# A change to a kernel

A Trainium2 kernel in raw Bass. Each change is traced through the code before it is run; then its result is given, and at the end why.

## The inputs

From the reference program:

~~~python
kernel_name = 'mk_conv_seq_d1_conv_nhwc256_r4_7c1208'
~~~

The reference program's inputs, by name, type and shape:

~~~text
x: float32 [32, 56, 56, 64]
L0_conv_norm1_w: float32 [64]
L0_conv_norm1_b: float32 [64]
L0_conv_qkv_w: float32 [192, 64]
L0_conv_proj_w: float32 [64, 64]
L0_conv_proj_b: float32 [64]
L0_conv_cpb_w1: float32 [128, 2]
L0_conv_cpb_b1: float32 [128]
L0_conv_cpb_w2: float32 [8, 128]
L0_conv_h_times: float32 []
L0_conv_pow_para: float32 []
L0_conv_ws_scalar: float32 []
L0_conv_ws_scalar2: float32 []
L0_conv_norm2_w: float32 [64]
L0_conv_norm2_b: float32 [64]
L0_conv_fc1_w: float32 [256, 64]
L0_conv_fc1_b: float32 [256]
L0_conv_fc2_w: float32 [64, 256]
L0_conv_fc2_b: float32 [64]
~~~

## The kernel

This version passes the check below.

~~~python
from contextlib import ExitStack
import numpy as np
import concourse.bass as bass
from concourse import mybir
F32 = mybir.dt.float32
F16 = mybir.dt.float16
ACT = mybir.ActivationFunctionType
ALU = mybir.AluOpType
AX_X = mybir.AxisListType.X
WIN = 7
N = WIN * WIN
SHIFT = 3
HEADS = 8
D = 8
C = HEADS * D
HID = 4 * C
PAIRS = 4
W0 = 64
R = W0 + N
RM = R + 8
T = PAIRS * 2 * N
UP = 2 * PAIRS
UT = 2 * T
HT = UT // 2
HK = HEADS * N
SPAN = 2 * WIN - 1
KEYS = N - 1
BIAS = 2 * KEYS
HALF = KEYS // 2
VC = 2 * D + 2
EPS = 1e-5
U = 8
NVEC = 23 + SPAN
NWT = 768
RING = 4
LAG = 4
FIRST = 7
def swin_block(nc, x, c_vec, c_weights, c_projb, c_keys, c_diag, c_shift, out):
    NSB = x.shape[0]
    ctx = ExitStack()
    with ctx:
        def sb(name, shape, dt=F32):
            return ctx.enter_context(nc.sbuf_tensor(name, shape, dt))
        def ps(name, shape):
            return ctx.enter_context(nc.psum_tensor(name, shape, F32))
        def sem(name):
            return ctx.enter_context(nc.semaphore(name))
        vec = sb("vec", [128, NVEC])
        weights = sb("weights", [128, NWT])
        diag = sb("diag", [RM, 2 * 4, N], F16)
        shiftw = sb("shiftw", [RM, 4, 3, N], F16)
        projb = sb("projb", [R, C])
        n1w, n1b, n2w, n2b, fc2b, lopart, cpbb1 = (vec[:, n:n + 1] for n in range(7))
        b1 = vec[:, 7:9]
        cpbw1 = vec[:, 9:11]
        cpbw2 = vec[:, 11:11 + HEADS]
        scal = vec[:, 19:23]
        line = vec[:, 23:23 + SPAN]
        ident = weights[:, 0:128]
        wqk = weights[:, 128:256]
        wproj = weights[:, 256:320]
        w1 = weights[:, 320:576]
        wv = weights[:, 576:640].rearrange("c (e f) -> c e f", e=2)
        w2 = weights[:, 640:768].rearrange("k (a c) -> k a c", a=2)
        st = sb("st", [128, 12, 4])
        tab = sb("tab", [128, 8, SPAN])
        sides = sb("sides", [128, 2, SPAN])
        hidden = sb("hidden", [128, SPAN, SPAN])
        first = sb("first", [W0 + HEADS, N])
        heads = sb("heads", [W0 + HEADS, HALF, N])
        mhalf = sb("mhalf", [R, UP])
        bias_t = sb("bias_t", [BIAS, HEADS, N])
        bias_hi = sb("bias_hi", [BIAS, HEADS, N], F16)
        bias_rows = sb("bias_rows", [BIAS, HEADS, N], F16)
        xin = [sb(f"xin{r}", [R, UP, C]) for r in range(RING)]
        xres = [sb(f"xres{r}", [R, UP, C]) for r in range(RING)]
        sum1 = sb("sum1", [R, UP])
        y0 = sb("y0", [R, UP, C])
        sq1 = sb("sq1", [R, UP, C])
        ss1 = sb("ss1", [R, UP])
        veps1 = sb("veps1", [R, UP])
        rstd1 = sb("rstd1", [R, UP])
        y1 = sb("y1", [R, UP, C])
        yT = sb("yT", [2 * C, UT // 2])
        hl = sb("hl", [128, 2, 2, 2, T // 2], F16)
        qp = [[sb(f"qp{n}{b}", [128, HEADS, T], F16) for b in range(2)] for n in range(2)]
        kp = [[sb(f"kp{n}{b}", [128, HEADS, T], F16) for b in range(2)] for n in range(2)]
        vx = [sb(f"vx{r}", [R, 16, 4, VC]) for r in range(RING)]
        nm = [sb(f"nm{n}", [RM, 2 * 4], F16) for n in range(LAG)]
        nmd = [sb(f"nmd{n}", [RM, 2 * 4, N], F16) for n in range(LAG)]
        pT = [sb(f"pT{n}", [R, 2, 4, N]) for n in range(LAG)]
        rec = sb("rec", [R, 4 * PAIRS, 2])
        on = sb("on", [R, UP, C])
        oT = sb("oT", [2 * C, 4, R])
        sum2 = sb("sum2", [R, UP])
        z0 = sb("z0", [R, UP, C])
        sq2 = sb("sq2", [R, UP, C])
        ss2 = sb("ss2", [R, UP])
        veps2 = sb("veps2", [R, UP])
        rstd2 = sb("rstd2", [R, UP])
        z1 = sb("z1", [R, UP, C])
        zT = sb("zT", [2 * C, UT // 2])
        gl = sb("gl", [128, 2, 2, UT // 2])
        mT = sb("mT", [2 * C, UP, W0])
        res = [sb(f"res{r}", [R, UP * C]) for r in range(2)]
        parts = nc.dram_tensor("parts", [RING, 2, 2, 2, D, HEADS, T], F16, kind="Internal").ap()
        spread = nc.dram_tensor("spread", [HEADS, KEYS, N], F32, kind="Internal").ap()
        S = ps("S", [128, 512])
        ST = ps("ST", [128, 2, 512])
        O = ps("O", [128, 512])
        M = ps("M", [128, 4, 512])
        c_vec_in = sem("c_vec_in")
        c_weights_in = sem("c_weights_in")
        c_const_in = sem("c_const_in")
        c_keys_in = [[sem(f"c_keys_in{n}{b}") for b in range(2)] for n in range(2)]
        c_zero = sem("c_zero")
        c_blank = sem("c_blank")
        c_values = sem("c_values")
        c_chain = sem("c_chain")
        c_scaled = sem("c_scaled")
        c_act = sem("c_act")
        c_pool = sem("c_pool")
        c_tb = sem("c_tb")
        c_heads = sem("c_heads")
        c_spread = sem("c_spread")
        c_rows_in = sem("c_rows_in")
        c_bias = sem("c_bias")
        c_q = [[sem(f"c_q{n}{b}") for b in range(2)] for n in range(2)]
        s_x = [sem(f"s_x{r}") for r in range(RING)]
        s_sum1 = sem("s_sum1")
        s_y0 = sem("s_y0")
        s_sq1 = sem("s_sq1")
        s_ss1 = sem("s_ss1")
        s_ve1 = sem("s_ve1")
        s_rs1 = sem("s_rs1")
        s_y1 = sem("s_y1")
        s_xres = sem("s_xres")
        s_yTp = sem("s_yTp")
        s_yT = sem("s_yT")
        s_qk = sem("s_qk")
        s_hi = sem("s_hi")
        s_lo = sem("s_lo")
        s_parts = [sem(f"s_parts{b}") for b in range(2)]
        s_q = [[sem(f"s_q{n}{b}") for b in range(2)] for n in range(2)]
        s_vp = sem("s_vp")
        s_vx = sem("s_vx")
        s_sc = sem("s_sc")
        s_nm = sem("s_nm")
        s_nmd = sem("s_nmd")
        s_sh = sem("s_sh")
        s_e = sem("s_e")
        s_pv = sem("s_pv")
        s_rec = sem("s_rec")
        s_on = sem("s_on")
        s_oTp = sem("s_oTp")
        s_oT = sem("s_oT")
        s_pj = sem("s_pj")
        s_att = sem("s_att")
        s_sum2 = sem("s_sum2")
        s_z0 = sem("s_z0")
        s_sq2 = sem("s_sq2")
        s_ss2 = sem("s_ss2")
        s_ve2 = sem("s_ve2")
        s_rs2 = sem("s_rs2")
        s_z1 = sem("s_z1")
        s_zTp = sem("s_zTp")
        s_zT = sem("s_zT")
        s_f = sem("s_f")
        s_g = sem("s_g")
        s_m = sem("s_m")
        s_mT = sem("s_mT")
        s_mo = sem("s_mo")
        s_res = sem("s_res")
        s_out = [sem(f"s_out{r}") for r in range(2)]
        ZEROED = RING + 2
        BLANK = 3
        VALUES = 3 * RING
        C_EXP, C_BASE, C_HID = 2, 10, 19
        def on_chip(u):
            return not isinstance(u, int) or 0 <= u < NSB
        def later(u, k=1):
            return not isinstance(u, int) or u >= k
        def rounds(eng, body):
            for i in range(-3, FIRST):
                body(i, i % 4)
            last = FIRST + 4 * ((NSB - 3 - FIRST) // 4)
            with eng.Fori(FIRST, last - 3, 4) as i:
                for t in range(4):
                    body(i + t, (FIRST + t) % 4)
            for i in range(last, NSB + 4):
                body(i, i % 4)
        def at_unit(i, k, back):
            return i + (k - back) // U, (k - back) % U
        def loaded(u, r):
            return 8 * u + 32 - 8 * (r % RING)
        block = ctx.enter_context(nc.Block())
        @block.sync
        def _(sp):
            sp.dma_start(vec[:], c_vec).then_inc(c_vec_in, 16)
            def held(value):
                return value if isinstance(value, int) else sp.snap(value)
            def load(u, r):
                src, used = [x[u, w] for w in range(2)], held(u - RING + 1)
                if later(u, RING):
                    sp.wait_ge(s_xres, used)
                else:
                    sp.wait_ge(c_zero, u + 1)
                for w in range(2):
                    sp.dma_start(xin[r % RING][W0 * w:W0 * w + N], src[w]).then_inc(s_x[r % RING], 16)
            def store(u, r):
                dst, made = [out[u, w] for w in range(2)], held(u + 1)
                sp.wait_ge(s_res, made)
                for w in range(2):
                    sp.dma_start(dst[w], res[r % 2][W0 * w:W0 * w + N].rearrange("n (a c) -> n a c", c=C)
                                 ).then_inc(s_out[r % 2], 16)
            def write_parts(u, r):
                sp.wait_ge(s_lo, u + 1)
                for b in range(2):
                    for qk in range(2):
                        sp.dma_start(parts[r % RING, b, qk].rearrange("s d h t -> (d h) s t"),
                                     hl[C * qk:C * qk + C, :, b].rearrange("m s a t -> m s (a t)")).then_inc(s_parts[b], 16)
            def load_weights():
                sp.dma_start(weights[:], c_weights).then_inc(c_weights_in, 16)
            def load_constants():
                for dst, src in ((diag, c_diag), (shiftw, c_shift), (projb, c_projb)):
                    sp.dma_start(dst[:], src).then_inc(c_const_in, 16)
            def load_keys(n):
                for b in range(2):
                    sp.dma_start(kp[n][b][0:BIAS], c_keys).then_inc(c_keys_in[n][b], 16)
            def spread_bias():
                sp.wait_ge(c_heads, 3)
                for half in range(2):
                    sp.dma_start(spread[:, HALF * half:HALF * half + HALF], heads[W0 * half:W0 * half + HEADS]
                                 ).then_inc(c_spread, 16)
                sp.wait_ge(c_spread, 32)
                for half in range(2):
                    sp.dma_start(bias_t[KEYS * half:KEYS * half + KEYS], spread.rearrange("h k q -> k h q")
                                 ).then_inc(c_rows_in, 16)
            def read_parts(u, r, b):
                if b == 0 and later(u, 2):
                    sp.wait_ge(s_sh, U * u - U)
                sp.wait_ge(s_parts[b], 32 * u + 32)
                q, k, landed = qp[r % 2][b], kp[r % 2][b], s_q[r % 2][b]
                both = [parts[r % RING, b, qk].rearrange("s d h t -> (s d) h t") for qk in range(2)]
                sp.dma_start(q[BIAS:BIAS + 2 * D], both[0]).then_inc(landed, 16)
                sp.dma_start(k[BIAS:BIAS + 2 * D], both[1]).then_inc(landed, 16)
                sp.dma_start(q[BIAS + 2 * D:BIAS + 4 * D], both[0]).then_inc(landed, 16)
                sp.dma_start(k[BIAS + 2 * D:BIAS + 3 * D], parts[r % RING, b, 1, 1]).then_inc(landed, 16)
                sp.dma_start(k[BIAS + 3 * D:BIAS + 4 * D], parts[r % RING, b, 1, 0]).then_inc(landed, 16)
            def body(i, m):
                a, n, g = i + 1, i + 3, i - 4
                if on_chip(n):
                    load(n, m + 3)
                if isinstance(i, int) and i == -3:
                    load_weights()
                if isinstance(i, int) and i == -2:
                    load_constants()
                    load_keys(0)
                    spread_bias()
                if on_chip(g):
                    store(g, m)
                if on_chip(a):
                    write_parts(a, m + 1)
                    read_parts(a, m + 1, 0)
                    read_parts(a, m + 1, 1)
                if isinstance(i, int) and i == -1:
                    load_keys(1)
            rounds(sp, body)
            for r in range(2):
                sp.wait_ge(s_out[r], 16 * NSB)
        @block.gpsimd
        def _(pool):
            for r in range(RING):
                nc.gpsimd.memset(xin[r][:], 0.0).then_inc(c_zero, 1)
            nc.gpsimd.memset(mhalf[:], -0.5).then_inc(c_zero, 1)
            nc.gpsimd.memset(mT[:], 0.0).then_inc(c_zero, 1)
            def power_of_distance():
                pool.wait_ge(c_chain, C_BASE)
                nc.gpsimd.tensor_tensor(tab[:, 3, :], tab[:, 2, :], tab[:, 7, :], ALU.pow).then_inc(c_pool, 1)
            def blank_values(r):
                nc.gpsimd.memset(vx[r][:], 0.0).then_inc(c_values, 1)
                pool.wait_ge(c_values, 3 * r + 1)
                nc.gpsimd.memset(vx[r][0:N, :, :, 2 * D:2 * D + 1], 1.0).then_inc(c_values, 1)
                nc.gpsimd.memset(vx[r][W0:W0 + N, :, :, 2 * D + 1:2 * D + 2], 1.0).then_inc(c_values, 1)
                pool.wait_ge(c_values, 3 * r + 3)
            pool.wait_ge(c_zero, ZEROED)
            blank_values(0)
            blank_values(1)
            power_of_distance()
            def shift_rows(u, j):
                g = U * u + j
                pool.wait_ge(s_nm, g + 1)
                if later(u) or j >= LAG:
                    pool.wait_ge(s_sh, g + 1 - LAG)
                nc.gpsimd.tensor_tensor(nmd[j % LAG][:], diag[:], nm[j % LAG][:].unsqueeze(2).broadcast_to([RM, 2 * 4, N]),
                                        ALU.mult).then_inc(s_nmd, 1)
            def ln1_rstd(u):
                pool.wait_ge(s_ve1, u + 1)
                if later(u):
                    pool.wait_ge(s_y1, u)
                nc.gpsimd.tensor_tensor(rstd1[:], veps1[:], mhalf[:], ALU.pow).then_inc(s_rs1, 1)
            def ln1_rows(u):
                pool.wait_ge(s_rs1, u + 1)
                if later(u):
                    pool.wait_ge(s_yTp, u)
                nc.gpsimd.tensor_tensor(y1[:], y0[:], rstd1[:].unsqueeze(2).broadcast_to([R, UP, C]),
                                        ALU.mult).then_inc(s_y1, 1)
            def keep_residual(u, r):
                pool.wait_ge(s_x[r % RING], loaded(u, r))
                if later(u, RING):
                    pool.wait_ge(s_res, u - RING + 1)
                nc.gpsimd.tensor_tensor(xres[r % RING][:], xin[r % RING][:], projb[:].unsqueeze(1).broadcast_to([R, UP, C]),
                                        ALU.add).then_inc(s_xres, 1)
            def ln2_rstd(u):
                pool.wait_ge(s_ve2, u + 1)
                if later(u):
                    pool.wait_ge(s_z1, u)
                nc.gpsimd.tensor_tensor(rstd2[:], veps2[:], mhalf[:], ALU.pow).then_inc(s_rs2, 1)
            def ln2_rows(u):
                pool.wait_ge(s_rs2, u + 1)
                if later(u):
                    pool.wait_ge(s_zTp, u)
                nc.gpsimd.tensor_tensor(z1[:], z0[:], rstd2[:].unsqueeze(2).broadcast_to([R, UP, C]),
                                        ALU.mult).then_inc(s_z1, 1)
            def body(i, m):
                f, n, d = i + 2, i + 3, i - 2
                if isinstance(i, int) and i == 0:
                    blank_values(2)
                    blank_values(3)
                    pool.wait_ge(c_const_in, 48)
                for k in range(U):
                    if k == 0 and on_chip(i):
                        keep_residual(i, m)
                    if on_chip(i):
                        shift_rows(i, k)
                    if k == 1 and on_chip(f):
                        ln1_rows(f)
                    if k == 4 and on_chip(d):
                        ln2_rstd(d)
                        ln2_rows(d)
                    if k == 7 and on_chip(n):
                        ln1_rstd(n)
            rounds(pool, body)
        @block.scalar
        def _(act):
            act.wait_ge(c_vec_in, 16)
            act.wait_ge(c_chain, C_EXP)
            nc.scalar.activation(st[:, 1, :], st[:, 0, :], ACT.Exp, scale=-1.0).then_inc(c_act, 1)
            act.wait_ge(c_act, 1)
            nc.scalar.activation(st[:, 2, 0:3], st[:, 1, 0:3], ACT.Ln, bias=1.0).then_inc(c_act, 1)
            def place_bias(n, b):
                act.wait_ge(c_bias, 1)
                nc.scalar.activation(qp[n][b][0:BIAS].rearrange("p h (w q) -> p h w q", q=N),
                                     bias_rows[:].unsqueeze(2).broadcast_to([BIAS, HEADS, 8, N]), ACT.Copy).then_inc(c_q[n][b], 1)
            def square1(u):
                act.wait_ge(s_y0, u + 1)
                if later(u):
                    act.wait_ge(s_ss1, u)
                nc.scalar.activation(sq1[:], y0[:], ACT.Square).then_inc(s_sq1, 1)
            def high_parts(u):
                act.wait_ge(s_qk, u + 1)
                if later(u):
                    for b in range(2):
                        act.wait_ge(s_parts[b], 32 * u)
                nc.scalar.activation(hl[:, 0].rearrange("m b a t -> m a b t"),
                                     M[:, 0:2, 0:HT].rearrange("m a (b t) -> m a b t", b=2), ACT.Copy).then_inc(s_hi, 1)
            def place_v(u, r):
                act.wait_ge(s_vp, u + 1)
                if not later(u, RING):
                    act.wait_ge(c_values, 3 * u + 3)
                dst = vx[r % RING][:].rearrange("n s h f -> n (s h) f")
                for e in range(2):
                    rows = slice(W0 * e, W0 * e + N)
                    nc.scalar.activation(dst[rows, :, D * e:D * e + D].rearrange("n (a s) d -> n a s d", a=2),
                                         M[rows, 2:4, 0:256].rearrange("n a (s d) -> n a s d", d=D),
                                         ACT.Copy).then_inc(s_vx, 1)
            def exp(u, j):
                g = U * u + j
                act.wait_ge(s_sh, g + 1)
                if later(u) or j >= LAG:
                    act.wait_ge(s_pv, g + 1 - LAG)
                nc.scalar.activation(pT[j % LAG][:].rearrange("k w h q -> k (w h q)"), ST[0:R, j % 2, 0:HK],
                                     ACT.Exp).then_inc(s_e, 1)
            def evac_oT(u):
                act.wait_ge(s_oTp, u + 1)
                if later(u):
                    act.wait_ge(s_pj, u)
                nc.scalar.activation(oT[:], M[:, 3, :].rearrange("c (p r) -> c p r", p=4)[:, :, 0:R], ACT.Copy).then_inc(s_oT, 1)
            def square2(u):
                act.wait_ge(s_z0, u + 1)
                if later(u):
                    act.wait_ge(s_ss2, u)
                nc.scalar.activation(sq2[:], z0[:], ACT.Square).then_inc(s_sq2, 1)
            def gelu(u, c):
                act.wait_ge(s_f, 2 * u + 1 + c)
                if c == 0 and later(u):
                    act.wait_ge(s_m, u)
                nc.scalar.activation(gl[:, c], M[:, 2 * c:2 * c + 2, 0:HT], ACT.Gelu,
                                     bias=b1[:, c:c + 1]).then_inc(s_g, 1)
            def evac_m(u):
                act.wait_ge(s_m, u + 1)
                if later(u):
                    act.wait_ge(s_mo, u)
                nc.scalar.activation(mT[:, :, 0:N], M[:, 2, 0:HT].rearrange("c (w n) -> c w n", n=N),
                                     ACT.Identity, bias=fc2b[:, 0:1]).then_inc(s_mT, 1)
            def body(i, m):
                a, n, c, d, e = i + 1, i + 3, i - 1, i - 2, i - 3
                if isinstance(i, int) and i == 0:
                    place_bias(0, 1)
                    act.wait_ge(c_zero, ZEROED)
                for k in range(U):
                    if isinstance(i, int) and i == 0 and k in (5, 7):
                        place_bias(1, k // 7)
                    if k == 0 and on_chip(a):
                        high_parts(a)
                    if k == 1 and on_chip(a):
                        place_v(a, m + 1)
                    u, j = at_unit(i, k, 2)
                    if on_chip(u):
                        exp(u, j)
                    if k == 0 and on_chip(d):
                        square2(d)
                    if k == 2 and on_chip(e):
                        gelu(e, 0)
                        gelu(e, 1)
                    if k == 3 and on_chip(n):
                        square1(n)
                    if k == 4 and on_chip(c):
                        evac_oT(c)
                    if k == 5 and on_chip(e):
                        evac_m(e)
            rounds(act, body)
        @block.vector
        def _(dve):
            steps = [0]
            def then(ins):
                steps[0] += 1
                ins.then_inc(c_chain, 1)
                dve.wait_ge(c_chain, steps[0])
            V = nc.vector
            V.memset(S[:], -1.0).then_inc(c_blank, 1)
            V.memset(ST[:], 0.0).then_inc(c_blank, 1)
            V.memset(O[:], 1.0).then_inc(c_blank, 1)
            dve.wait_ge(c_vec_in, 16)
            then(V.scalar_tensor_tensor(st[:, 0, 0:3], scal[:, 0:3], -1.0, scal[:, 0:3], ALU.mult, ALU.max))
            then(V.tensor_scalar(st[:, 0, 3:4], scal[:, 3:4], 1.0, None, ALU.mult))
            then(V.tensor_scalar(st[:, 3, 0:3], scal[:, 0:3], 0.0, None, ALU.max))
            dve.wait_ge(c_act, 1)
            then(V.tensor_scalar(st[:, 4, 0:1], st[:, 1, 3:4], 1.0, None, ALU.add))
            then(V.reciprocal(st[:, 5, 0:1], st[:, 4, 0:1]))
            then(V.tensor_scalar(tab[:, 7, :], line, 0.0, st[:, 5, 0:1], ALU.mult, ALU.add))
            dve.wait_ge(c_act, 2)
            then(V.tensor_tensor(st[:, 6, 0:3], st[:, 3, 0:3], st[:, 2, 0:3], ALU.add))
            then(V.tensor_scalar(tab[:, 0, :], line, st[:, 6, 0:1], None, ALU.mult))
            then(V.scalar_tensor_tensor(tab[:, 1, :], tab[:, 0, :], -1.0, tab[:, 0, :], ALU.mult, ALU.max))
            then(V.tensor_scalar(tab[:, 2, :], tab[:, 1, :], st[:, 6, 1:2], 1e-6, ALU.mult, ALU.add))
            then(V.reciprocal(st[:, 7, 0:1], st[:, 6, 2:3]))
            then(V.tensor_scalar(tab[:, 4, :], tab[:, 0, :], 0.0, None, ALU.is_lt))
            then(V.tensor_scalar(tab[:, 5, :], tab[:, 0, :], 0.0, None, ALU.is_gt))
            then(V.tensor_tensor(tab[:, 6, :], tab[:, 5, :], tab[:, 4, :], ALU.subtract))
            dve.wait_ge(c_pool, 1)
            then(V.scalar_tensor_tensor(tab[:, 1, :], tab[:, 3, :], st[:, 7, 0:1], tab[:, 6, :], ALU.mult, ALU.mult))
            then(V.tensor_scalar(sides[:, 0, :], tab[:, 1, :], cpbw1[:, 0:1], None, ALU.mult))
            then(V.tensor_scalar(sides[:, 1, :], tab[:, 1, :], cpbw1[:, 1:2], cpbb1, ALU.mult, ALU.add))
            then(V.tensor_tensor(hidden[:], sides[:, 0, :].unsqueeze(2).broadcast_to([128, SPAN, SPAN]),
                                 sides[:, 1, :].unsqueeze(1).broadcast_to([128, SPAN, SPAN]), ALU.add))
            then(V.tensor_scalar(hidden[:], hidden[:], 0.0, None, ALU.max))
            dve.wait_ge(c_weights_in, 16)
            V.tensor_scalar(wqk[:, 0:C], wqk[:, 0:C], float(D) ** -0.5, None, ALU.mult).then_inc(c_scaled, 1)
            def gather_heads():
                dve.wait_ge(c_tb, 1)
                then(V.tensor_copy(first[:], S[0:W0 + HEADS, 0:N]))
                for src, lo, hi in ((S[0:W0 + HEADS, N:10 * N], 0, 9), (ST[0:W0 + HEADS, 0, 0:10 * N], 9, 19),
                                    (ST[0:W0 + HEADS, 1, 0:5 * N], 19, 24)):
                    part = V.tensor_tensor(heads[:, lo:hi, :], src.rearrange("h (k q) -> h k q", q=N),
                                           first[:].unsqueeze(1).broadcast_to([W0 + HEADS, hi - lo, N]), ALU.subtract)
                    part.then_inc(c_heads, 1)
            def place_bias(n, b):
                dve.wait_ge(c_rows_in, 32)
                then(V.tensor_copy(bias_hi[:], bias_t[:]))
                V.scalar_tensor_tensor(bias_rows[:], bias_hi[:], lopart[0:BIAS], bias_t[:], ALU.mult, ALU.add).then_inc(c_bias, 1)
                dve.wait_ge(c_bias, 1)
                V.tensor_copy(qp[n][b][0:BIAS].rearrange("p h (w q) -> p h w q", q=N),
                              bias_rows[:].unsqueeze(2).broadcast_to([BIAS, HEADS, 8, N])).then_inc(c_q[n][b], 1)
            def ln1_sum(u, r):
                dve.wait_ge(s_x[r % RING], loaded(u, r))
                V.tensor_reduce(sum1[:], xin[r % RING][:], AX_X, ALU.add).then_inc(s_sum1, 1)
            def ln1_center(u, r):
                dve.wait_ge(s_sum1, u + 1)
                if later(u):
                    dve.wait_ge(s_y1, u)
                    dve.wait_ge(s_sq1, u)
                V.scalar_tensor_tensor(y0[:], sum1[:].unsqueeze(2).broadcast_to([R, UP, C]), -1.0 / C, xin[r % RING][:],
                                       ALU.mult, ALU.add).then_inc(s_y0, 1)
            def ln1_var(u):
                dve.wait_ge(s_sq1, u + 1)
                V.tensor_reduce(ss1[:], sq1[:], AX_X, ALU.add).then_inc(s_ss1, 1)
                dve.wait_ge(s_ss1, u + 1)
                if later(u):
                    dve.wait_ge(s_rs1, u)
                V.tensor_scalar(veps1[:], ss1[:], 1.0 / C, EPS, ALU.mult, ALU.add).then_inc(s_ve1, 1)
            def evac_yT(u):
                dve.wait_ge(s_yTp, u + 1)
                if later(u):
                    dve.wait_ge(s_vp, u)
                V.tensor_scalar(yT[:].rearrange("c (p w n) -> c p w n", p=4, w=2),
                                M[:, 1, :].rearrange("c (p w n) -> c p w n", w=2, n=W0)[:, :, :, 0:N], n1w[:, 0:1], n1b[:, 0:1], ALU.mult, ALU.add).then_inc(s_yT, 1)
            def low_parts(u):
                dve.wait_ge(s_hi, u + 1)
                V.tensor_tensor(hl[:, 1].rearrange("m b a t -> m a b t"),
                                M[:, 0:2, 0:HT].rearrange("m a (b t) -> m a b t", b=2),
                                hl[:, 0].rearrange("m b a t -> m a b t"), ALU.subtract).then_inc(s_lo, 1)
            def neg_max(u, j):
                g = U * u + j
                dve.wait_ge(s_sc, g + 1)
                if later(u) or j >= LAG:
                    dve.wait_ge(s_nmd, g + 1 - LAG)
                V.tensor_reduce(nm[j % LAG][:], S[0:RM, 0:HK].rearrange("q (h n) -> q h n", n=N),
                                AX_X, ALU.max, negate=True).then_inc(s_nm, 1)
            def normalise(u, b):
                dve.wait_ge(s_pv, U * u + 4 * b + 4)
                o = O[0:R, 0:PAIRS * 4 * VC].rearrange("r (a f) -> r a f", f=VC)
                V.reciprocal(rec[:], o[:, :, 2 * D:VC]).then_inc(s_rec, 1)
                dve.wait_ge(s_rec, 2 * u + b + 1)
                if b == 0 and later(u):
                    dve.wait_ge(s_oTp, u)
                V.tensor_tensor(on[:, PAIRS * b:PAIRS * b + PAIRS, :].rearrange("r p (h e d) -> r (p h) e d", e=2, d=D),
                                o[:, :, 0:2 * D].rearrange("r a (e d) -> r a e d", d=D),
                                rec[:].unsqueeze(3).broadcast_to([R, 4 * PAIRS, 2, D]), ALU.mult).then_inc(s_on, 1)
            def add_attention(u, r):
                dve.wait_ge(s_pj, u + 1)
                dve.wait_ge(s_xres, u + 1)
                held = xres[r % RING][:].rearrange("r (p h) c -> r p h c", h=2)
                V.tensor_tensor(held, M[0:R, 0:2, 0:4 * C].rearrange("r h (p c) -> r p h c", c=C), held,
                                ALU.add).then_inc(s_att, 1)
            def ln2_sum(u, r):
                dve.wait_ge(s_att, u + 1)
                V.tensor_reduce(sum2[:], xres[r % RING][:], AX_X, ALU.add).then_inc(s_sum2, 1)
            def ln2_center(u, r):
                dve.wait_ge(s_sum2, u + 1)
                if later(u):
                    dve.wait_ge(s_z1, u)
                    dve.wait_ge(s_sq2, u)
                V.scalar_tensor_tensor(z0[:], sum2[:].unsqueeze(2).broadcast_to([R, UP, C]), -1.0 / C, xres[r % RING][:],
                                       ALU.mult, ALU.add).then_inc(s_z0, 1)
            def ln2_var(u):
                dve.wait_ge(s_sq2, u + 1)
                V.tensor_reduce(ss2[:], sq2[:], AX_X, ALU.add).then_inc(s_ss2, 1)
                dve.wait_ge(s_ss2, u + 1)
                if later(u):
                    dve.wait_ge(s_rs2, u)
                V.tensor_scalar(veps2[:], ss2[:], 1.0 / C, EPS, ALU.mult, ALU.add).then_inc(s_ve2, 1)
            def evac_zT(u):
                dve.wait_ge(s_zTp, u + 1)
                if later(u):
                    dve.wait_ge(s_f, 2 * u)
                V.tensor_scalar(zT[:].rearrange("c (p w n) -> c p w n", p=4, w=2),
                                M[:, 2, :].rearrange("c (p w n) -> c p w n", w=2, n=W0)[:, :, :, 0:N], n2w[:, 0:1], n2b[:, 0:1], ALU.mult, ALU.add).then_inc(s_zT, 1)
            def result(u, r):
                dve.wait_ge(s_mo, u + 1)
                if later(u, 2):
                    dve.wait_ge(s_out[r % 2], 16 * u - 16 * (r % 2))
                V.tensor_tensor(res[r % 2][:], M[0:R, 3, :], xres[r % RING][:].rearrange("r p c -> r (p c)"),
                                ALU.add).then_inc(s_res, 1)
            def body(i, m):
                a, f, n, c, d, e, g = i + 1, i + 2, i + 3, i - 1, i - 2, i - 3, i - 4
                if isinstance(i, int) and i == -2:
                    gather_heads()
                if isinstance(i, int) and i == 0:
                    place_bias(0, 0)
                for k in range(U):
                    if k == 0:
                        if on_chip(d):
                            ln2_sum(d, m + 2)
                        if on_chip(e):
                            evac_zT(e)
                        if on_chip(c):
                            normalise(c, 0)
                    if k == 4 and on_chip(c):
                        normalise(c, 1)
                    if on_chip(i):
                        neg_max(i, k)
                    if k == 0:
                        if on_chip(g):
                            result(g, m)
                        if on_chip(d):
                            ln2_center(d, m + 2)
                    if k == 1:
                        if on_chip(a):
                            low_parts(a)
                        if on_chip(d):
                            ln2_var(d)
                    if k == 2 and on_chip(n):
                        ln1_sum(n, m + 3)
                    if k == 3 and on_chip(n):
                        ln1_center(n, m + 3)
                    if k == 4 and on_chip(f):
                        evac_yT(f)
                    if k == 5 and on_chip(n):
                        ln1_var(n)
                    if k == 6 and on_chip(c):
                        add_attention(c, m + 3)
            rounds(dve, body)
        @block.tensor
        def _(pe):
            MM = nc.tensor.matmul
            pe.wait_ge(c_vec_in, 16)
            pe.wait_ge(c_blank, BLANK)
            pe.wait_ge(c_chain, C_HID)
            for n in range(HALF + 1):
                for half in range(2):
                    kr, kc = divmod(HALF * half + n if n else 0, WIN)
                    dst = S[:] if n < 10 else ST[:, n // 10 - 1, :]
                    mm = MM(dst[W0 * half:W0 * half + HEADS, N * (n % 10):N * (n % 10) + N], cpbw2,
                            hidden[:, kr:kr + WIN, kc:kc + WIN], start=True, stop=True, tile_position=(0, W0 * half))
            mm.then_inc(c_tb, 1)
            def span(j):
                return T // 2 * (j % 2) + 2 * N * ((j % 4) // 2)
            def variant(r, j):
                return 2 * (r % 4 == 3 and j >= 4) + (j % 4 == 3)
            def scores(u, r, j):
                b = j // 4
                if later(u) or j >= 1:
                    pe.wait_ge(s_nm, U * u + j)
                if j % 4 == 0:
                    pe.wait_ge(s_q[r % 2][b], 80 * (u // 2) + 80)
                    if not later(u, 2):
                        pe.wait_ge(c_q[u % 2][b], 1)
                        pe.wait_ge(c_keys_in[u % 2][b], 16)
                q, key, v = qp[r % 2][b], kp[r % 2][b], variant(r, j)
                for w in range(2):
                    t = slice(span(j) + N * w, span(j) + N * w + N)
                    for hp in range(4):
                        for e in range(2):
                            mm = MM(S[W0 * e:W0 * e + N, N * (4 * w + hp):N * (4 * w + hp + 1)], q[:, 2 * hp + e, t],
                                    key[:, 2 * hp + e, t], start=(w == 0 and hp == 0), stop=(v == 0), skip_group_check=True)
                first = 0 if v >= 2 else 4
                for e in range(2 if v else 0):
                    mm = MM(S[W0 * e:W0 * e + N, N * first:HK], shiftw[:, v, 2, :],
                            diag[:, first:8, :].rearrange("r h n -> r (h n)"), start=False, stop=True, skip_group_check=True)
                mm.then_inc(s_sc, 1)
            def scores_T(u, r, j):
                q, key = qp[r % 2][j // 4], kp[r % 2][j // 4]
                if later(u) or j >= 2:
                    pe.wait_ge(s_e, U * u + j - 1)
                for w in range(2):
                    t = slice(span(j) + N * w, span(j) + N * w + N)
                    for hp in range(4):
                        for e in range(2):
                            MM(ST[W0 * e:W0 * e + N, j % 2, N * (4 * w + hp):N * (4 * w + hp + 1)], key[:, 2 * hp + e, t],
                               q[:, 2 * hp + e, t], start=(w == 0 and hp == 0), stop=False, skip_group_check=True)
            def shift(u, r, j):
                pe.wait_ge(s_nmd, U * u + j + 1)
                for e in range(2):
                    mm = MM(ST[W0 * e:W0 * e + N, j % 2, 0:HK], shiftw[:, variant(r, j), e, :],
                            nmd[j % LAG][:].rearrange("r h n -> r (h n)"), start=False, stop=True, skip_group_check=True)
                mm.then_inc(s_sh, 1)
            def times_v(u, r, j):
                p = j % 4
                pe.wait_ge(s_e, U * u + j + 1)
                if j == 0:
                    pe.wait_ge(s_vx, 2 * u + 2)
                if p == 0 and (later(u) or j == 4):
                    pe.wait_ge(s_on, 2 * u + j // 4)
                window = 8 * (j % 2) + 4 * (j // 4) + 2 * ((j % 4) // 2)
                for hp in range(4):
                    for w in range(2):
                        mm = MM(O[W0 * w:W0 * w + N, (4 * p + hp) * VC:(4 * p + hp + 1) * VC],
                                pT[j % LAG][:, w, hp, :], vx[r % RING][:, window + w, hp, :],
                                start=True, stop=True, tile_position=(0, W0 * w))
                mm.then_inc(s_pv, 1)
            def turn_tokens(bank, src, sem_out):
                tokens = src[:].rearrange("r p c -> r (p c)")
                for q in range(4):
                    mm = nc.tensor.transpose(M[:, bank, 2 * W0 * q:2 * W0 * q + R], tokens[:, 2 * C * q:2 * C * q + 2 * C],
                                             ident[0:R, 0:R])
                mm.then_inc(sem_out, 1)
            def turn_y(u, e):
                pe.wait_ge(s_y1, u + 1)
                if on_chip(e):
                    pe.wait_ge(s_g, 2 * e + 1)
                elif later(u):
                    pe.wait_ge(s_lo, u)
                turn_tokens(1, y1, s_yTp)
            def project_qk(u, d):
                pe.wait_ge(s_yT, u + 1)
                if on_chip(d):
                    pe.wait_ge(s_att, d + 1)
                for h in range(2):
                    rows = slice(C * h, C * h + C)
                    mm = MM(M[:, h, 0:HT], wqk[rows, :], yT[rows, :], start=True, stop=True)
                mm.then_inc(s_qk, 1)
            def room_for_v(u, e, g):
                if on_chip(e):
                    pe.wait_ge(s_zT, e + 1)
                elif later(u):
                    pe.wait_ge(s_vx, 2 * u)
                if on_chip(g):
                    pe.wait_ge(s_res, g + 1)
            def project_v(u):
                for s in range(8):
                    for h in range(2):
                        for e in range(2):
                            rows = slice(C * h, C * h + C)
                            mm = MM(M[W0 * e:W0 * e + N, 2 + h, 32 * s:32 * s + 32], yT[rows, N * s:N * s + N],
                                    wv[rows, e, :], start=True, stop=True, tile_position=(C * h, W0 * e))
                mm.then_inc(s_vp, 1)
            def turn_o(u, e, a):
                pe.wait_ge(s_on, 2 * u + 2)
                if not on_chip(e):
                    pe.wait_ge(s_vx, 2 * a + 2)
                turn_tokens(3, on, s_oTp)
            def project_out(u, f):
                pe.wait_ge(s_oT, u + 1)
                if on_chip(f):
                    pe.wait_ge(s_yT, f + 1)
                for q in range(4):
                    for h in range(2):
                        rows = slice(C * h, C * h + C)
                        mm = MM(M[0:R, h, C * q:C * q + C], oT[rows, q, :], wproj[rows, :], start=True, stop=True)
                mm.then_inc(s_pj, 1)
            def turn_z(u, e, a):
                pe.wait_ge(s_z1, u + 1)
                if on_chip(e):
                    pe.wait_ge(s_mT, e + 1)
                else:
                    pe.wait_ge(s_vx, 2 * a + 2)
                turn_tokens(2, z1, s_zTp)
            def fc1(u, c):
                for h in range(2):
                    rows = slice(C * h, C * h + C)
                    mm = MM(M[:, 2 * c + h, 0:HT], w1[rows, 128 * c:128 * c + 128], zT[rows, :], start=True, stop=True)
                mm.then_inc(s_f, 1)
            def fc1_low(u, a, d):
                pe.wait_ge(s_zT, u + 1)
                if on_chip(a):
                    pe.wait_ge(s_lo, a + 1)
                elif on_chip(d):
                    pe.wait_ge(s_att, d + 1)
                fc1(u, 0)
            def fc1_high(u, a, g):
                if on_chip(a):
                    pe.wait_ge(s_vx, 2 * a + 2)
                elif on_chip(g):
                    pe.wait_ge(s_res, g + 1)
                fc1(u, 1)
            def fc2(u):
                pe.wait_ge(s_g, 2 * u + 2)
                for c in range(2):
                    for h in range(2):
                        mm = MM(M[C * h:C * h + C, 2, 0:HT], w2[:, c, :], gl[:, c, h, :],
                                start=(c == 0), stop=(c == 1), tile_position=(0, C * h), skip_group_check=True)
                mm.then_inc(s_m, 1)
            def turn_back(u):
                pe.wait_ge(s_mT, u + 1)
                src = mT[:].rearrange("c w n -> c (w n)")
                for q in range(4):
                    mm = nc.tensor.transpose(M[0:R, 3, 2 * C * q:2 * C * q + 2 * C], src[:, 2 * W0 * q:2 * W0 * q + R],
                                             ident[:])
                mm.then_inc(s_mo, 1)
            def body(i, m):
                a, f, c, d, e, g = i + 1, i + 2, i - 1, i - 2, i - 3, i - 4
                if i == -2:
                    pe.wait_ge(c_weights_in, 16)
                    pe.wait_ge(c_scaled, 1)
                if i == 0:
                    pe.wait_ge(c_const_in, 48)
                for k in range(U):
                    u2, j2 = at_unit(i, k, 2)
                    r2 = m if k >= 2 else m + 3
                    u4, j4 = at_unit(i, k, 4)
                    r4 = m if k >= 4 else m + 3
                    if k == 0 and on_chip(g):
                        turn_back(g)
                    if on_chip(i):
                        scores(i, m, k)
                    if k == 1 and on_chip(a):
                        room_for_v(a, e, g)
                    if on_chip(u2):
                        scores_T(u2, r2, j2)
                    if k == 0 and on_chip(a):
                        project_qk(a, d)
                    if k == 1 and on_chip(a):
                        project_v(a)
                    if k == 2 and on_chip(e):
                        fc1_low(e, a, d)
                    if k == 3 and on_chip(e):
                        fc1_high(e, a, g)
                    if k == 4 and on_chip(f):
                        turn_y(f, e)
                    if k == 5 and on_chip(c):
                        turn_o(c, e, a)
                    if k == 6 and on_chip(c):
                        project_out(c, f)
                    if k == 7 and on_chip(d):
                        turn_z(d, e, a)
                    if on_chip(u2):
                        shift(u2, r2, j2)
                    if on_chip(u4):
                        times_v(u4, r4, j4)
                    if k == 4 and on_chip(e):
                        fc2(e)
            for i in range(-3, NSB + 4):
                body(i, i % 4)
def shape_constants():
    ident = np.eye(128, dtype=np.float32)
    co = np.stack(np.meshgrid(np.arange(WIN), np.arange(WIN), indexing="ij")).reshape(2, -1)
    keys = np.zeros((BIAS, HEADS, 8, N), np.float16)
    lopart = np.zeros((128, 1), np.float32)
    lopart[KEYS:BIAS] = -1.0
    for row in range(BIAS):
        keys[row, :, :, N - 2 - row % KEYS] = 1.0
    part = np.where(np.arange(WIN) < WIN - SHIFT, 0, 1)
    prow, pcol = part[co[0]], part[co[1]]
    diag = np.zeros((RM, 2, 4, N), np.float16)
    shiftw = np.zeros((RM, 4, 3, N), np.float16)
    for e in range(2):
        diag[W0 * e:W0 * e + N] = np.eye(N)[:, None, None, :]
        shiftw[W0 * e:W0 * e + N, :, e] = 1.0
    for w in range(2):
        for r in range(2):
            for c in range(2):
                row = 4 * w + 2 * r + c
                for first, factor in ((N, 24992.0), (R, 8.0)):
                    diag[first + row] = 0.0
                    diag[first + row, w] = np.where((prow == r) & (pcol == c), -40000.0, 0.0)
                    for v in range(4):
                        unseen = ((prow != r) & bool(v // 2)) | ((pcol != c) & bool(v % 2 and w == 1))
                        shiftw[first + row, v, :] = np.where(unseen, factor, 0.0)
    line = (np.arange(-(WIN - 1), WIN, dtype=np.float32) / np.float32(WIN - 1)).astype(np.float32)
    return ident, keys.reshape(BIAS, HEADS, 8 * N), lopart, diag.reshape(RM, 8, N), shiftw, line
def kernel(x, L0_conv_norm1_w, L0_conv_norm1_b, L0_conv_qkv_w, L0_conv_proj_w, L0_conv_proj_b, L0_conv_cpb_w1,
           L0_conv_cpb_b1, L0_conv_cpb_w2, L0_conv_h_times, L0_conv_pow_para, L0_conv_ws_scalar, L0_conv_ws_scalar2,
           L0_conv_norm2_w, L0_conv_norm2_b, L0_conv_fc1_w, L0_conv_fc1_b, L0_conv_fc2_w, L0_conv_fc2_b):
    import concourse.bacc as bacc
    from concourse.bass_utils import run_bass_kernel_spmd
    B, H, W, _ = x.shape
    nh, nw = H // WIN, W // WIN
    def rows(a):
        return np.broadcast_to(np.asarray(a).reshape(1, -1), (R, np.asarray(a).size))
    xs = np.roll(np.asarray(x), (-SHIFT, -SHIFT), axis=(1, 2))
    xs = xs.reshape(B, nh, WIN, PAIRS, 2, WIN, C).transpose(0, 1, 4, 2, 5, 3, 6).reshape(B * nh // 2, 2, 2, N, PAIRS, C)
    xs = xs.transpose(0, 2, 3, 1, 4, 5).reshape(B * nh // 2, 2, N, UP, C)
    ident, keys, lopart, diag, shiftw, line = shape_constants()
    def twice(a):
        a = np.asarray(a)
        return np.tile(a.reshape(C, a.size // C), (2, 1))
    def every(*a):
        return np.broadcast_to(np.concatenate([np.asarray(v).reshape(-1) for v in a]), (128, sum(np.asarray(v).size for v in a)))
    qkv = np.asarray(L0_conv_qkv_w).reshape(3, HEADS, D, C)
    fc2_wT = np.asarray(L0_conv_fc2_w).T.reshape(2, 128, C).transpose(1, 0, 2)
    vectors = [twice(L0_conv_norm1_w), twice(L0_conv_norm1_b), twice(L0_conv_norm2_w), twice(L0_conv_norm2_b),
               twice(L0_conv_fc2_b), lopart, np.asarray(L0_conv_cpb_b1).reshape(128, 1),
               np.asarray(L0_conv_fc1_b).reshape(2, 128).T, np.asarray(L0_conv_cpb_w1), np.asarray(L0_conv_cpb_w2).T,
               every(L0_conv_h_times, L0_conv_ws_scalar, L0_conv_ws_scalar2, L0_conv_pow_para), every(line)]
    matrices = [ident, twice(qkv[0:2].transpose(3, 0, 2, 1)), twice(np.asarray(L0_conv_proj_w).T),
                twice(np.asarray(L0_conv_fc1_w).T), twice(qkv[2].reshape(4, 2, D, C).transpose(3, 1, 0, 2)),
                fc2_wT.reshape(128, 2 * C)]
    ins = {
        "x": xs, "c_vec": np.concatenate(vectors, axis=1), "c_weights": np.concatenate(matrices, axis=1),
        "c_projb": rows(L0_conv_proj_b), "c_keys": keys, "c_diag": diag, "c_shift": shiftw,
    }
    nc = bacc.Bacc("TRN2", target_bir_lowering=False, num_devices=1)
    arrays, aps = {}, {}
    for name, a in ins.items():
        a = np.ascontiguousarray(a)
        arrays["in_" + name] = a
        aps[name] = nc.dram_tensor("in_" + name, a.shape, mybir.dt.from_np(a.dtype), kind="ExternalInput").ap()
    out = nc.dram_tensor("out", xs.shape, F32, kind="ExternalOutput").ap()
    swin_block(nc, out=out, **aps)
    r = run_bass_kernel_spmd(nc, [arrays], core_ids=[0])
    got = r.results[0]["out"]
    got = got.reshape(B * nh // 2, 2, N, 2, PAIRS, C).transpose(0, 3, 1, 2, 4, 5)
    got = got.reshape(B, nh, 2, WIN, WIN, PAIRS, C).transpose(0, 1, 3, 5, 2, 4, 6).reshape(B, H, W, C)
    return np.roll(got, (SHIFT, SHIFT), axis=(1, 2))
~~~

## The check

Each version is built for the chip and then run in the instruction-level simulator with its race detector on. The run must end, and the outputs must be finite and agree with the reference within bounds. A version can fail by a data race, a semaphore race, a deadlock, NaN or inf, wrong values, a read of memory that it has not written, or a refusal by the build. The simulator fills memory that was never written with NaN and refuses most reads of bytes that still belong to an earlier tile.

## Change 1, to the kernel above

~~~diff
--- before.py
+++ after.py
@@ -31,7 +31,7 @@
 EPS = 1e-5
 U = 8
 NVEC = 23 + SPAN
-NWT = 768
+NWT = 896
 RING = 4
 LAG = 4
 FIRST = 7
@@ -58,10 +58,10 @@
         line = vec[:, 23:23 + SPAN]
         ident = weights[:, 0:128]
         wqk = weights[:, 128:256]
-        wproj = weights[:, 256:320]
-        w1 = weights[:, 320:576]
-        wv = weights[:, 576:640].rearrange("c (e f) -> c e f", e=2)
-        w2 = weights[:, 640:768].rearrange("k (a c) -> k a c", a=2)
+        wproj = weights[:, 256:384]
+        w1 = weights[:, 384:640]
+        wv = weights[:, 640:768].rearrange("c (e f) -> c e f", e=2)
+        w2 = weights[:, 768:896].rearrange("k (a c) -> k a c", a=2)
         st = sb("st", [128, 12, 4])
         tab = sb("tab", [128, 8, SPAN])
         sides = sb("sides", [128, 2, SPAN])
@@ -173,7 +173,7 @@
         s_res = sem("s_res")
         s_out = [sem(f"s_out{r}") for r in range(2)]
         ZEROED = RING + 2
-        BLANK = 3
+        BLANK = 4
         VALUES = 3 * RING
         C_EXP, C_BASE, C_HID = 2, 10, 19
         def on_chip(u):
@@ -371,8 +371,8 @@
                 dst = vx[r % RING][:].rearrange("n s h f -> n (s h) f")
                 for e in range(2):
                     rows = slice(W0 * e, W0 * e + N)
-                    nc.scalar.activation(dst[rows, :, D * e:D * e + D].rearrange("n (a s) d -> n a s d", a=2),
-                                         M[rows, 2:4, 0:256].rearrange("n a (s d) -> n a s d", d=D),
+                    nc.scalar.activation(dst[rows, :, D * e:D * e + D],
+                                         M[rows, 2, :].rearrange("n (s d) -> n s d", d=D),
                                          ACT.Copy).then_inc(s_vx, 1)
             def exp(u, j):
                 g = U * u + j
@@ -441,6 +441,7 @@
             V.memset(S[:], -1.0).then_inc(c_blank, 1)
             V.memset(ST[:], 0.0).then_inc(c_blank, 1)
             V.memset(O[:], 1.0).then_inc(c_blank, 1)
+            V.memset(M[:], 0.0).then_inc(c_blank, 1)
             dve.wait_ge(c_vec_in, 16)
             then(V.scalar_tensor_tensor(st[:, 0, 0:3], scal[:, 0:3], -1.0, scal[:, 0:3], ALU.mult, ALU.max))
             then(V.tensor_scalar(st[:, 0, 3:4], scal[:, 3:4], 1.0, None, ALU.mult))
@@ -531,7 +532,7 @@
                 dve.wait_ge(s_pj, u + 1)
                 dve.wait_ge(s_xres, u + 1)
                 held = xres[r % RING][:].rearrange("r (p h) c -> r p h c", h=2)
-                V.tensor_tensor(held, M[0:R, 0:2, 0:4 * C].rearrange("r h (p c) -> r p h c", c=C), held,
+                V.tensor_tensor(held, M[0:R, 0, :].rearrange("r (p h c) -> r p h c", h=2, c=C), held,
                                 ALU.add).then_inc(s_att, 1)
             def ln2_sum(u, r):
                 dve.wait_ge(s_att, u + 1)
@@ -662,11 +663,11 @@
                     pe.wait_ge(s_vx, 2 * u + 2)
                 if p == 0 and (later(u) or j == 4):
                     pe.wait_ge(s_on, 2 * u + j // 4)
-                window = 8 * (j % 2) + 4 * (j // 4) + 2 * ((j % 4) // 2)
+                window = 8 * (j // 4) + 4 * ((j % 4) // 2) + j % 2
                 for hp in range(4):
                     for w in range(2):
                         mm = MM(O[W0 * w:W0 * w + N, (4 * p + hp) * VC:(4 * p + hp + 1) * VC],
-                                pT[j % LAG][:, w, hp, :], vx[r % RING][:, window + w, hp, :],
+                                pT[j % LAG][:, w, hp, :], vx[r % RING][:, window + 2 * w, hp, :],
                                 start=True, stop=True, tile_position=(0, W0 * w))
                 mm.then_inc(s_pv, 1)
             def turn_tokens(bank, src, sem_out):
@@ -699,11 +700,9 @@
                     pe.wait_ge(s_res, g + 1)
             def project_v(u):
                 for s in range(8):
-                    for h in range(2):
-                        for e in range(2):
-                            rows = slice(C * h, C * h + C)
-                            mm = MM(M[W0 * e:W0 * e + N, 2 + h, 32 * s:32 * s + 32], yT[rows, N * s:N * s + N],
-                                    wv[rows, e, :], start=True, stop=True, tile_position=(C * h, W0 * e))
+                    for e in range(2):
+                        mm = MM(M[W0 * e:W0 * e + N, 2, C * s:C * s + C], yT[:, N * s:N * s + N], wv[:, e, :],
+                                start=True, stop=True, tile_position=(0, W0 * e))
                 mm.then_inc(s_vp, 1)
             def turn_o(u, e, a):
                 pe.wait_ge(s_on, 2 * u + 2)
@@ -715,9 +714,9 @@
                 if on_chip(f):
                     pe.wait_ge(s_yT, f + 1)
                 for q in range(4):
-                    for h in range(2):
-                        rows = slice(C * h, C * h + C)
-                        mm = MM(M[0:R, h, C * q:C * q + C], oT[rows, q, :], wproj[rows, :], start=True, stop=True)
+                    for w in range(2):
+                        mm = MM(M[W0 * w:W0 * w + N, 0, 2 * C * q:2 * C * q + 2 * C], oT[:, q, W0 * w:W0 * w + N], wproj,
+                                start=True, stop=True, tile_position=(0, W0 * w))
                 mm.then_inc(s_pj, 1)
             def turn_z(u, e, a):
                 pe.wait_ge(s_z1, u + 1)
@@ -845,6 +844,11 @@
     def twice(a):
         a = np.asarray(a)
         return np.tile(a.reshape(C, a.size // C), (2, 1))
+    def apart(a):
+        a = np.asarray(a).reshape(C, -1, a.shape[-1])
+        both = np.zeros((2, C, a.shape[1], 2, a.shape[2]), np.float32)
+        both[0, :, :, 0], both[1, :, :, 1] = a, a
+        return both.reshape(2 * C, -1)
     def every(*a):
         return np.broadcast_to(np.concatenate([np.asarray(v).reshape(-1) for v in a]), (128, sum(np.asarray(v).size for v in a)))
     qkv = np.asarray(L0_conv_qkv_w).reshape(3, HEADS, D, C)
@@ -853,8 +857,9 @@
                twice(L0_conv_fc2_b), lopart, np.asarray(L0_conv_cpb_b1).reshape(128, 1),
                np.asarray(L0_conv_fc1_b).reshape(2, 128).T, np.asarray(L0_conv_cpb_w1), np.asarray(L0_conv_cpb_w2).T,
                every(L0_conv_h_times, L0_conv_ws_scalar, L0_conv_ws_scalar2, L0_conv_pow_para), every(line)]
-    matrices = [ident, twice(qkv[0:2].transpose(3, 0, 2, 1)), twice(np.asarray(L0_conv_proj_w).T),
-                twice(np.asarray(L0_conv_fc1_w).T), twice(qkv[2].reshape(4, 2, D, C).transpose(3, 1, 0, 2)),
+    matrices = [ident, twice(qkv[0:2].transpose(3, 0, 2, 1)), apart(np.asarray(L0_conv_proj_w).T),
+                twice(np.asarray(L0_conv_fc1_w).T),
+                apart(qkv[2].reshape(4, 2, D, C).transpose(3, 1, 0, 2).reshape(C, 2, C // 2)),
                 fc2_wT.reshape(128, 2 * C)]
     ins = {
         "x": xs, "c_vec": np.concatenate(vectors, axis=1), "c_weights": np.concatenate(matrices, axis=1),
~~~

### Trace

1. The diff, in order.
   - `NWT` goes from 768 to 896. `wproj` is now `weights[:, 256:384]`, `w1` 384:640, `wv` 640:768 and `w2` 768:896.
   - `BLANK` goes from 3 to 4, and a fourth `c_blank` increment comes from `V.memset(M[:], 0.0)`.
   - `place_v` reads `M[rows, 2, :]`, 512 columns, instead of 256 in each of banks 2 and 3.
   - `add_attention` reads `M[0:R, 0, :]` instead of banks 0 and 1.
   - `times_v` gets a new `window` index and a stride of `2 * w`.
   - `project_v` issues 16 matmuls with K=128 into bank 2.
   - `project_out` issues 8 matmuls with K=128 into bank 0, rows 0-48 and 64-112.
   - The host gains `apart`, and `matrices` uses it for proj and V.

2. Weight widths: 128 + 128 + 128 + 256 + 128 + 128 = 896, equal to `NWT` and in slice order. The DMA `weights[:]` and `c_weights` are both [128, 896]. The tile grows by 512 bytes per partition. The large tiles (`qp` and `kp` 50176, `vx` 18432, `xin` and `xres` 16384) and the rest come to roughly 145 KiB, well under 208.

3. `apart` on proj: `a` is (64, 1, 64) and `both` is (2, 64, 1, 2, 64). Rows 0-63 fill columns 0-63, rows 64-127 fill columns 64-127, and the rest is zero. On V: the input (64, 2, 32) gives `both` (2, 64, 2, 2, 32), so the columns are (e, half, hp, d). `wv[:, e, :]` is then [128, 64], column 32*half + 8*hp + d, block diagonal in half. The in-place scale touches only `wqk[:, 0:C]`, columns 128-191, and those have not moved.

4. `project_v`: lhsT is `yT[:, N*s:N*s+N]` [128, 49], rhs is [128, 64], and out is `M[64e:64e+49, 2, 64s:64s+64]`. The last trip, s=7, ends at column 512, exactly one bank. Tile position (0, 64e) has a full row span and a column start equal to the output partition; `times_v` has that form with K=113. Could a zero meet NaN in the other half? `evac_yT` writes all 128 rows and 392 columns from transposed, finite `y1`, so the zero products stay zero.

5. `place_v`: group index 8s + 4*half + hp of 64 lands in `dst` viewed as `(s h)`, so vx window = 2s + half. Both operands are [49, 64, 8]. What does `times_v` want? Unit j has half = j%2 and s = 2*(j//2) + w. j=0, w=1: s=1, window 2; code 0 + 2. j=3, w=0: s=2, half 1, window 5; code 0 + 4 + 1 = 5. j=7, w=1: s=7, window 15; code 8 + 4 + 1 + 2 = 15. The indices agree.

6. `project_out`: `oT[:, q, 64w:64w+49]` is [128, 49] and `wproj` is [128, 128], written at columns 128q to 128q+127. q=3 ends at 512. The column is (q, half, c), and `add_attention` splits it `(p h c)` against `held` [R, 4, 2, 64]. `oT` rows are (half, channel) because `turn_tokens` turns 128 columns, that is UP 2q and 2q+1. The values match.

7. Rows 49-63 of bank 0 are no longer written by `project_out`, yet `M[0:R, 0, :]` reads them. Who wrote them? `V.memset(M[:], 0.0)` covers all 512 columns; `project_qk` and `fc1_low` later write all 128 partitions, columns 0-391. The pad rows therefore hold finite leftovers, and columns 392-511 hold zero. Is the memset ordered? PE waits `c_blank` >= 4 before its first matmul, and the four DVE memsets supply exactly 4. Later readers of M wait on PE work.

8. Do the leftovers spread? They enter `xres` rows 49-63, then `z0`, `ss2` and `z1` in those same rows. Reductions run along the free axis only, and `veps2` has EPS added, so the power stays finite. In `turn_z` the pad rows become columns 49-63 of each 128, skipped by `[:, :, :, 0:N]`. `result` adds pad rows, and `store` takes only rows W0*w to W0*w+N. `keep_residual` rewrites `xres` for the next round, so nothing accumulates.

9. Are those pad reads ordered with PE writers? For i=10, `project_qk(11)` at k=0 waits `s_att` >= 9 (d=8). `fc1_low(7)` at k=2 writes bank 0 after `s_lo` >= 12. `project_out(9)` follows at k=6. The Trainium skill's TensorE page says matmuls complete in program order, so `s_pj` on the last one covers the earlier bank 0 writes too. In the tail, where a is off chip and d is still on chip, `fc1_low` takes the `s_att` branch.

10. Bank 2 now carries columns 256-511 of V. Other users: `turn_z` (read by `evac_zT`), `fc1_high`, `fc2` (read by `evac_m`). `room_for_v` waits `s_zT` >= e+1, otherwise `s_vx` >= 2u; `fc1_high(e)` waits `s_vx` >= 2a+2; `turn_z` waits `s_mT`. In the early trips without e, `turn_z` waits `s_vx`. These waits name whole instructions, so the wider columns are covered.

11. Banks 1 and 3 lose a writer and a reader. Does any ordering vanish with them? No wait was removed: `room_for_v` still holds `s_res` >= g+1, which protects bank 3 between `turn_back` and `fc1_high`. `turn_o` follows `fc2`, which waited `s_g` 2e+2. Bank 1 passes from `evac_yT` to `project_qk` through `s_yT`, and from `gelu` to `turn_y` through `s_g` 2e+1.

12. `start=True` in banks 0 and 2: each new matmul is a complete group. The skill's PSUM page says a start clears the whole bank on the touched quadrants. Is a partial sum open there? The `fc2` group in bank 2 closes inside its own call, and no other M group accumulates. The two column tiles use quadrants 0-1 and 2-3, with one row tile, so no row-tile collision arises.

13. Counts: `s_vx` still rises 2 per unit, and `s_vp`, `s_pj` and `s_att` 1 each. The extra memset adds nothing to `c_chain`, so `C_HID` = 19 holds.

14. Weighing: no fault was found. The riskiest new access is the read of bank 0 rows 49-63 in `add_attention`; the `M` memset with `BLANK = 4` closes its initialisation, and `project_qk`'s wait on `s_att` its ordering. The forecast is that the version passes.

Verdict before the run: it passes the check (chance of passing: 92 in 100).

### Result

The version passed the check. It also gave the right result on a Trainium2 chip.

## Why change 1 passed

A near version read memory that it had not written, or went out of bounds:

~~~text
RuntimeError: Attempt to read data for psum tensor M (id: 4) accessed memory that's partially uninitialized
~~~

From that version to this one:

~~~diff
--- before.py
+++ after.py
@@ -174,5 +174,5 @@
         s_out = [sem(f"s_out{r}") for r in range(2)]
         ZEROED = RING + 2
-        BLANK = 3
+        BLANK = 4
         VALUES = 3 * RING
         C_EXP, C_BASE, C_HID = 2, 10, 19
@@ -442,4 +442,5 @@
             V.memset(ST[:], 0.0).then_inc(c_blank, 1)
             V.memset(O[:], 1.0).then_inc(c_blank, 1)
+            V.memset(M[:], 0.0).then_inc(c_blank, 1)
             dve.wait_ge(c_vec_in, 16)
             then(V.scalar_tensor_tensor(st[:, 0, 0:3], scal[:, 0:3], -1.0, scal[:, 0:3], ALU.mult, ALU.max))
~~~

The weakest place is the new read in `add_attention`, `M[0:R, 0, :]`. It covers 113 rows and all 512 columns of bank 0. The new `project_out` writes only `M[W0 * w:W0 * w + N, 0, ...]`, which is rows 0-48 and 64-112. Rows 49-63 must come from elsewhere. `project_qk` and `fc1_low` write all 128 partitions of that bank, but only columns `0:HT`, 0-391. Columns 392-511 of rows 49-63 have no matmul writer, so only `V.memset(M[:], 0.0)` gives them a value. `BLANK = 4` makes TensorE wait for that memset before its first matmul.

The near version differs only in that memset and the count. It stopped with "psum tensor M (id: 4) accessed memory that's partially uninitialized". The message names no instruction; the likely reader is `add_attention`, since its operand contains those bytes.

The old kernel wrote `M[0:R, h, C * q:C * q + C]` for the full R rows and read just `0:4 * C`, so every byte read was written.

The deciding rule, that PSUM must be written before it is read, comes from the check and its message. The pad values stay harmless: LayerNorm reduces each row alone, the transposes carry pad rows to columns that `0:N` skips, and `store` leaves them out.

The trace in hindsight. The forecast was right. Step 7 decided it: it found that `project_out` leaves rows 49-63 unwritten, saw that the other writers stop at column 391, and closed the gap with the memset and the count of 4. Step 8 kept the leftovers out of the output. The near version's error confirms that the memset is needed. The index and layout doubts of steps 3, 5 and 6 are settled by the right values.

One figure is false, in step 2: "roughly 145 KiB". The tiles add up to about 145,000 bytes, which is near 142 KiB; the room against 208 KiB is unaffected. No step rested on left-out lines.

To carry over. When matmuls are re-tiled so that they skip pad rows while the evacuation still reads a full rectangle, list for each pad row which columns the bank's other writers cover, and find an ordered write for the rest.
